# Deferring the stores of the first batch's fc weight sums, and finishing the last projection quarter in two separately stored halves

A Trainium2 kernel in Tile, reviewed for correctness before it was run.

## The reference

~~~python
import numpy as np
import jax
import jax.numpy as jnp
def _softmax(x, axis=-1):
    return jax.nn.softmax(x, axis=axis)
def _gelu(x):
    return jax.nn.gelu(x, approximate=True)
def _silu(x):
    return jax.nn.silu(x)
def _sigmoid(x):
    return jax.nn.sigmoid(x)
def _layernorm(x, axis=-1, eps=1e-05):
    m = jnp.mean(x, axis=axis, keepdims=True)
    v = jnp.var(x, axis=axis, keepdims=True)
    return (x - m) / jnp.sqrt(v + eps)
def _scatter_add(tgt, idx, src, axis=0):
    return tgt.at[idx].add(src)
def _segment_sum(src, seg, n):
    return jax.ops.segment_sum(src, seg, n)
kernel_name = 'mk_xattn_seq_d1_seqx_r4_95ed9b'
def setup_inputs(seed: int=0):
    np.random.seed(seed)
    _w = jnp.asarray
    def _rec_inputs():
        import jax
        import jax.numpy as jnp
        _rk = jax.random.key(seed)
        x = 7.22e-05 + 1 * jax.random.normal(jax.random.fold_in(_rk, 1), (4, 512, 512), jnp.float32)
        _lenS = 512 - jax.random.randint(jax.random.fold_in(_rk, 7), (4,), 0, max(1, 512 // 4) + 1, jnp.int32)
        _lenS2 = 512 - jax.random.randint(jax.random.fold_in(_rk, 8), (4,), 0, max(1, 512 // 4) + 1, jnp.int32)
        _ctx_2048P = jax.random.normal(jax.random.fold_in(_rk, 11), (4, 16, 512), jnp.float32)
        _ctx_2048c = jax.random.dirichlet(jax.random.fold_in(_rk, 511), 0.3 * jnp.ones((16,), jnp.float32), (4, 512))
        _ctx_2048t = jnp.einsum('bsk,bkd->bsd', _ctx_2048c, _ctx_2048P)
        _ctx_2048t = _ctx_2048t * jax.lax.rsqrt(jnp.mean(jnp.square(_ctx_2048t)) + 1e-12) * 0.953939
        ctx_2048 = 2.81802e-05 + 1.00001 * (_ctx_2048t + 0.3 * jax.random.normal(jax.random.fold_in(_rk, 611), (4, 512, 512), jnp.float32))
        _validS = jnp.arange(512)[None, :] < _lenS[:, None]
        _validS2 = jnp.arange(512)[None, :] < _lenS2[:, None]
        _causal = jnp.tril(jnp.ones((512, 512), dtype=bool))
        mask_BxS2_bf1 = jnp.ones((4, 512), dtype=bool)
        return (x, ctx_2048, mask_BxS2_bf1)
    x, ctx_2048, mask_BxS2_bf1 = _rec_inputs()
    def _L0_xattn_setup():
        import jax, jax.numpy as jnp
        import numpy as np
        D = 512
        H = 16
        HD = D // H
        INNER = 4 * D
        EPS = 1e-05
        def layer_norm(x, w, b):
            mu = jnp.mean(x, axis=-1, keepdims=True)
            var = jnp.mean(jnp.square(x - mu), axis=-1, keepdims=True)
            return (x - mu) * jax.lax.rsqrt(var + EPS) * w + b
        key = jax.random.key(seed)
        ks = jax.random.split(key, 12)
        B, LQ, LK = (4, 256, 512)
        std = 0.02
        inp = {'hidden_states': jax.random.normal(ks[0], (B, LQ, D), jnp.float32), 'encoder_hidden_states': jax.random.normal(ks[1], (B, LK, D), jnp.float32), 'encoder_attention_mask': jnp.ones((B, LK), dtype=bool), 'ln1_w': jnp.ones((D,), jnp.float32), 'ln1_b': jnp.zeros((D,), jnp.float32), 'q_w': jax.random.normal(ks[2], (D, D), jnp.float32) * std, 'q_b': jnp.zeros((D,), jnp.float32), 'k_w': jax.random.normal(ks[3], (D, D), jnp.float32) * std, 'k_b': jnp.zeros((D,), jnp.float32), 'v_w': jax.random.normal(ks[4], (D, D), jnp.float32) * std, 'v_b': jnp.zeros((D,), jnp.float32), 'cproj_w': jax.random.normal(ks[5], (D, D), jnp.float32) * std, 'cproj_b': jnp.zeros((D,), jnp.float32), 'ln2_w': jnp.ones((D,), jnp.float32), 'ln2_b': jnp.zeros((D,), jnp.float32), 'fc_w': jax.random.normal(ks[6], (D, INNER), jnp.float32) * std, 'fc_b': jnp.zeros((INNER,), jnp.float32), 'proj_w': jax.random.normal(ks[7], (INNER, D), jnp.float32) * std, 'proj_b': jnp.zeros((D,), jnp.float32)}
        return inp
    _L0_xattn_all = _L0_xattn_setup()
    _L0_xattn_in = {k: v for k, v in _L0_xattn_all.items() if k in ('ln1_w', 'ln1_b', 'q_w', 'q_b', 'k_w', 'k_b', 'v_w', 'v_b', 'cproj_w', 'cproj_b', 'ln2_w', 'ln2_b', 'fc_w', 'fc_b', 'proj_w', 'proj_b')}
    del _L0_xattn_all
    return {'x': x, 'ctx_2048': ctx_2048, 'mask_BxS2_bf1': mask_BxS2_bf1, 'L0_xattn_ln1_w': _L0_xattn_in['ln1_w'], 'L0_xattn_ln1_b': _L0_xattn_in['ln1_b'], 'L0_xattn_q_w': _L0_xattn_in['q_w'], 'L0_xattn_q_b': _L0_xattn_in['q_b'], 'L0_xattn_k_w': _L0_xattn_in['k_w'], 'L0_xattn_k_b': _L0_xattn_in['k_b'], 'L0_xattn_v_w': _L0_xattn_in['v_w'], 'L0_xattn_v_b': _L0_xattn_in['v_b'], 'L0_xattn_cproj_w': _L0_xattn_in['cproj_w'], 'L0_xattn_cproj_b': _L0_xattn_in['cproj_b'], 'L0_xattn_ln2_w': _L0_xattn_in['ln2_w'], 'L0_xattn_ln2_b': _L0_xattn_in['ln2_b'], 'L0_xattn_fc_w': _L0_xattn_in['fc_w'], 'L0_xattn_fc_b': _L0_xattn_in['fc_b'], 'L0_xattn_proj_w': _L0_xattn_in['proj_w'], 'L0_xattn_proj_b': _L0_xattn_in['proj_b']}
def reference(x, ctx_2048, mask_BxS2_bf1, L0_xattn_ln1_w, L0_xattn_ln1_b, L0_xattn_q_w, L0_xattn_q_b, L0_xattn_k_w, L0_xattn_k_b, L0_xattn_v_w, L0_xattn_v_b, L0_xattn_cproj_w, L0_xattn_cproj_b, L0_xattn_ln2_w, L0_xattn_ln2_b, L0_xattn_fc_w, L0_xattn_fc_b, L0_xattn_proj_w, L0_xattn_proj_b):
    import jax
    import jax.numpy as jnp
    def _L0_xattn_ref(hidden_states, encoder_hidden_states, encoder_attention_mask, ln1_w, ln1_b, q_w, q_b, k_w, k_b, v_w, v_b, cproj_w, cproj_b, ln2_w, ln2_b, fc_w, fc_b, proj_w, proj_b):
        import jax, jax.numpy as jnp
        import numpy as np
        D = 512
        H = 16
        HD = D // H
        INNER = 4 * D
        EPS = 1e-05
        def layer_norm(x, w, b):
            mu = jnp.mean(x, axis=-1, keepdims=True)
            var = jnp.mean(jnp.square(x - mu), axis=-1, keepdims=True)
            return (x - mu) * jax.lax.rsqrt(var + EPS) * w + b
        B, LQ, _ = hidden_states.shape
        LK = encoder_hidden_states.shape[1]
        residual = hidden_states
        x = layer_norm(hidden_states, ln1_w, ln1_b)
        q = (x @ q_w + q_b).reshape(B, LQ, H, HD).transpose(0, 2, 1, 3)
        k = (encoder_hidden_states @ k_w + k_b).reshape(B, LK, H, HD).transpose(0, 2, 1, 3)
        v = (encoder_hidden_states @ v_w + v_b).reshape(B, LK, H, HD).transpose(0, 2, 1, 3)
        scale = 1.0 / np.sqrt(HD).astype(np.float32)
        scores = jnp.einsum('bhqd,bhkd->bhqk', q, k) * scale
        mask = encoder_attention_mask[:, None, None, :]
        mask_value = jnp.finfo(scores.dtype).min
        scores = jnp.where(mask, scores, mask_value)
        attn = jax.nn.softmax(scores, axis=-1)
        out = jnp.einsum('bhqk,bhkd->bhqd', attn, v)
        out = out.transpose(0, 2, 1, 3).reshape(B, LQ, D)
        out = out @ cproj_w + cproj_b
        hidden = out + residual
        residual = hidden
        y = layer_norm(hidden, ln2_w, ln2_b)
        y = jax.nn.gelu(y @ fc_w + fc_b, approximate=True)
        y = y @ proj_w + proj_b
        return residual + y
    x = _L0_xattn_ref(x, ctx_2048, mask_BxS2_bf1, L0_xattn_ln1_w, L0_xattn_ln1_b, L0_xattn_q_w, L0_xattn_q_b, L0_xattn_k_w, L0_xattn_k_b, L0_xattn_v_w, L0_xattn_v_b, L0_xattn_cproj_w, L0_xattn_cproj_b, L0_xattn_ln2_w, L0_xattn_ln2_b, L0_xattn_fc_w, L0_xattn_fc_b, L0_xattn_proj_w, L0_xattn_proj_b)
    return x
_drawn_inputs = setup_inputs
def setup_inputs(seed=0):
    import zlib
    import numpy as np
    out = dict(_drawn_inputs(seed))
    spreads = {'L0_xattn_ln1_w': (1.0, 0.6),
     'L0_xattn_ln1_b': (0.0, 0.8),
     'L0_xattn_q_b': (0.0, 0.8),
     'L0_xattn_k_b': (0.0, 0.8),
     'L0_xattn_v_b': (0.0, 0.1),
     'L0_xattn_cproj_b': (0.0, 0.1),
     'L0_xattn_ln2_w': (1.0, 0.2),
     'L0_xattn_ln2_b': (0.0, 0.342),
     'L0_xattn_fc_b': (0.0, 0.1),
     'L0_xattn_proj_b': (0.0, 0.1)}
    factors = {'L0_xattn_q_w': 7.391, 'L0_xattn_k_w': 7.323}
    for name, (base, spread) in spreads.items():
        noise = np.random.default_rng([zlib.crc32(name.encode()), seed]).standard_normal(out[name].shape)
        drawn = base * np.exp(spread * noise) if base else spread * noise
        out[name] = jnp.asarray(drawn.astype(out[name].dtype))
    for name, factor in factors.items():
        out[name] = (out[name] * factor).astype(out[name].dtype)
    return out
~~~

## The kernel before

This version passed the check below.

Parts that the change does not touch are left out, as marked.

~~~python
from contextlib import ExitStack
import numpy as np
import concourse.bass as bass
import concourse.tile as tile
from concourse import mybir
from concourse.bass import ts
from concourse.masks import make_identity
from concourse._compat import with_exitstack
F32 = mybir.dt.float32
U8 = mybir.dt.uint8
AF = mybir.ActivationFunctionType
ALU = mybir.AluOpType
PSUM = bass.MemoryType.PSUM
FMAX = float(np.finfo(np.float32).max)
EPS = 1e-5
P = 128
B, L, D, H = 4, 512, 512, 16
HD = D // H
INNER = 4 * D
NT = L // P
ND = D // P
NG = ND
HG = H // NG
NF = INNER // P
NQ = 4
FQ = NF // NQ
NI = P // HD
NW = B * NG
SPLIT = 1
FIRST = 2
IN_G = (1, 3, 5, 7)
IN_XE = (25, 27, 29, 31)
SINGLE = 10
FOUND1, FOUND5, COPIED = ((0, 0),), ((0, 0), (0, 3)), ((0, 3),)
BY_ROW = ((1, 1), (1, 3))
BY_ACT = ((1, 2),)
NORM_ACT = BY_ACT + ((2, 0), (2, 1))
MW = 8
WARM = 9
PW = 2 * NT * HG * HD
LN1W, LN1B, QB, KB, LN2W, LN2B, FCB = 0, 4, 8, 12, 16, 20, 24
NVEC = 24 + NF
@with_exitstack
def xattn_block(ctx: ExitStack, tc: tile.TileContext, x, rawT, encT, mask, q_w, k_w, v_w, c_w, fc_w, p_w, vecs, rows, out):
    nc = tc.nc
    scale = float(np.float32(1.0) / np.sqrt(HD).astype(np.float32))
    def pools(stack, **bufs):
        return [stack.enter_context(tc.tile_pool(name=n, bufs=k)) for n, k in bufs.items()]
    const, keep, tiles, small = pools(ctx, const=1, keep=1, tiles=4, small=4)
    dram = ctx.enter_context(tc.tile_pool(name="dram", bufs=1, space=bass.MemoryType.DRAM))
    att = ctx.enter_context(ExitStack())
    one, two, five = pools(att, one=1, two=2, five=5)
    banks = [ctx.enter_context(tc.tile_pool(name=n, bufs=4, space=PSUM)) for n in ("ps_acc", "ps_last")]
    ctx.enter_context(tc.manual_schedule())
    ident = const.tile([P, P], F32, tag="ident", name="ident")
    vec = const.tile([P, NVEC], F32, tag="vec", name="vec")
    row = const.tile([P, 3, D], F32, tag="row", name="row")
    m8 = one.tile([P, L], U8, tag="m8", name="m8")
    nhalf = const.tile([P, NT], F32, tag="nhalf", name="nhalf")
    rn, rnT = (const.tile([P, HD], F32, tag=n, name=n) for n in ("rn", "rnT"))
    qb = const.tile([P, NG], F32, tag="qb", name="qb")
    wc = one.tile([P, ND, D], F32, tag="wc", name="wc")
    xe = one.tile([P, NI * (PW + 2 * HD)], F32, tag="xe", name="xe")
    gt = const.tile([P, NI * (PW + 2 * HD)], F32, tag="gt", name="gt")
    eT, xT = (xe[:, i * ND * L : (i + 1) * ND * L].rearrange("p (d l) -> p d l", d=ND) for i in range(2))
    gT = [gt[:, i * FQ * L : (i + 1) * FQ * L].rearrange("p (k l) -> p k l", k=FQ) for i in range(2)]
    pbt = const.tile([P, NF * D], F32, tag="pbt", name="pbt")
    ptt = const.tile([P, 3 * (NF // 2) * (D // 2)], F32, tag="ptt", name="ptt")
    pb = pbt.rearrange("p (c i n) -> p c i n", c=NF // 2, i=2)
    pt = ptt.rearrange("p (s c n) -> p s c n", s=3, c=NF // 2)
    ys = const.tile([P, 3, 2, L // 2], F32, tag="ys", name="ys")
    wsum = const.tile([P, 2, 3, 2, P], F32, tag="wsum", name="wsum")
    hid4 = const.tile([P, NT, D], F32, tag="hid4", name="hid4")
    hid2 = const.tile([P, 2, D], F32, tag="hid2", name="hid2")
# ... lines 75 to 90 left out
    S = {"gelu": [], "late": []}
    count = [0, 0, 0, 0, 0, 0]
    Q = [nc.sync]
    def acc_tile(name):
        n = count[5]
        count[5] += len(banks) > 1
        return banks[n // 4 % len(banks)].tile([P, D], F32, tag="acc", name=name)
    def ln_stat(key, t, src):
        if t == 0:
            S["mv", key] = small.tile([P, NT, 2], F32, tag="mv", name=f"mv{key[0]}_{key[1]}")
        st = small.tile([P, 6], F32, tag="st", name=f"st{key[0]}_{key[1]}_{t}")
        nc.vector.bn_stats(st, src)
        nc.vector.bn_aggr(S["mv", key][:, t, :], st)
    def ln_rs(key):
        ve = small.tile([P, NT], F32, tag="ve", name=f"ve{key[0]}_{key[1]}")
# ... lines 106 to 112 left out
        rs = small.tile([P, NT], F32, tag="rs", name=f"rs{key[0]}_{key[1]}")
        nc.gpsimd.tensor_tensor(rs, ve, nhalf, ALU.pow)
        S["rs", key] = rs
        if key in NORM_ACT:
            nm = small.tile([P, NT], F32, tag="nm", name=f"nm{key[0]}_{key[1]}")
# ... lines 118 to 144 left out
    def load_x(b):
        S["xn", b] = [tiles.tile([P, D], F32, tag="xn", name=f"xn1_{b}_{t}") for t in range(NT)]
# ... lines 147 to 157 left out
    def load_raw(b):
        S["xn", b] = [tiles.tile([P, L], F32, tag="xn", name=f"raw_{b}_{d}") for d in range(ND)]
        for d in range(ND):
            nc.sync.dma_start(out=S["xn", b][d], in_=rawT[b, ts(d, P), :])
    def store_rn(b):
        nc.vector.transpose(rnT, rn)
        d = S["rn", b] = dram.tile([2, L], F32, tag=f"rn{b}", name=f"rn{b}")
# ... lines 165 to 186 left out
    def make_mb(b):
        mb = one.tile([P, L], F32, tag="mb", name=f"mb_{b}")
# ... lines 189 to 191 left out
        S["mb", b] = mb
    def load_w(w, queue=None, names=("wk", "wq", "wv")):
        if w >= NW:
            return
# ... lines 196 to 223 left out
    def prep_v(w):
        b = w // NG
        v = five.tile([P, NT, P], F32, tag="v", name=f"v_{w}")
# ... lines 227 to 241 left out
    def prep_v_pair(w, later=False):
        pair = range(w, w + 2)
        for u in pair:
            S["v", u] = five.tile([P, NT, P], F32, tag="v", name=f"v_{u}")
# ... lines 246 to 268 left out
    def soften(w, qt, *heads):
        for h in heads:
            s = score_tile()
            mn = small.tile([P, 1], F32, tag="mn", bufs=2 * HG, name=f"mn_{w}_{qt}_{h}")
# ... lines 273 to 283 left out
    def block(w, half, fill, pairs, mid):
        q0, q1 = 2 * half, 2 * half + 1
        if half == 0:
            S["sums", w] = small.tile([P, NT, HG], F32, tag="sums", name=f"sums_{w}")
        tb = S["tb", w, half] = two.tile([P, NI, PW + 2 * HD], F32, tag="tb", name=f"tb_{w}_{half}")
# ... lines 289 to 298 left out
        rs = small.tile([P, 2, HG], F32, tag="rsum", name=f"rsum_{w}_{half}")
        nc.vector.reciprocal(rs, S["sums", w][:, 2 * half : 2 * half + 2, :])
        rr = one.tile([P, 2, HG, HD], F32, tag="rr", name=f"rr_{w}_{half}")
        nc.scalar.copy(rr, rs[:, :, :, None].broadcast_to([P, 2, HG, HD]))
        if not pairs:
            gelus()
# ... lines 305 to 307 left out
        )
        waiting.append((w, half))
        last = w == NW - 1 and half
        if last:
# ... lines 312 to 320 left out
    def exchange():
        while waiting and target(*waiting[0]) not in held:
            w, half = waiting.pop(0)
            held[target(w, half)] = w, half
            copies(w, half)
    def copies(w, half):
        tb, to = S["tb", w, half], target(w, half)
        if to == "pT":
            pT = one.tile([P, NI, PW + 2 * HD], F32, tag="pT", name=f"pT_{w}_{half}")
# ... lines 330 to 333 left out
        for d in range(1, NI):
            for i in (0, 2, 1, 3):
                j = (i + d) % NI
                nc.sync.dma_start(out=pT[ts(j, HD), i], in_=tb[ts(i, HD), j])
            if d == 1:
                between.pop((w, half), lambda: None)()
        S["pT", w, half] = pT
    def attend(w, half):
        b, g = divmod(w, NG)
        if g == 0 and half == 0:
            S["oT", b] = one.tile([P, NG, L], F32, tag="oT", name=f"oT_{b}")
# ... lines 345 to 365 left out
    def load_h(b, *ts_):
        if ("xa", b) not in S:
            S["xa", b] = dram.tile([L, D], F32, tag=f"xa{b}", name=f"xa{b}")
        for t in ts_:
            if b == B - 1:
                S["h", b, t] = k_q(t // 2, t % 2)
            else:
                S["h", b, t] = (
                    (hid2 if b else hid4)[:, t] if stays(b, t)
                    else tiles.tile([P, D], F32, tag="xn", name=f"h_{b}_{t}")
                )
            Q[0].dma_start(out=S["h", b, t], in_=x[b, ts(t, P), :])
            if stays(b, t):
                S["hid", b, t] = S["h", b, t]
    def c_bias(b):
        for t in range(NT):
            add_row(S["h", b, t], 0)
    def cproj(b, t):
# ... lines 384 to 388 left out
        if not stays(b, t):
            (nc.sync if b == B - 1 else nc.gpsimd).dma_start(out=S["xa", b][ts(t, P), :], in_=h)
    def cproj_last():
        b = B - 1
        wt, ot = (two.tile([P, NI, PW + 2 * HD], F32, tag="tb", name=n) for n in ("wct", "oTt"))
        wt, ot = (
            x.rearrange("p i n -> p (i n)")[:, : 8 * D].rearrange("p (n i f) -> p n i f", n=8, i=2) for x in (wt, ot)
        )
        a11, a21, a12, a22 = (S["oT", b][:, 2 * k : 2 * k + 2, ts(i, HL)] for k in range(2) for i in range(2))
        w11, w12, w21, w22 = (wc[:, 2 * k : 2 * k + 2, ts(j, HL)] for k in range(2) for j in range(2))
        t1, t2, t4, p1, u2, u3 = (wt[:, n] for n in range(6))
        s1, s2, s4 = (ot[:, n] for n in range(3))
        s3, t3 = a21, w12
        h = pbt[:, : NT * D].rearrange("p (t n) -> p t n", t=NT)
        q = {}
# ... lines 404 to 408 left out
        def join(engine, i, j, src):
            o = h[:, 2 * i : 2 * i + 2, ts(j, HL)]
            add(engine, o, src, o)
        def store(t):
            nc.sync.dma_start(out=S["xa", b][ts(t, P), :], in_=S["h", b, t])
        def one():
            b_sums(w11, w12, w21, w22, t1, t2, t3, t4)
            sub(s3, a11, a21)
        def two_():
            product(1, a11, w11)
            nc.scalar.copy(p1, q[1])
            product(2, a12, w21)
        def three():
            product(7, s3, t3)
        def sums():
            sub(s2, a22, s3)
            sub(s4, a12, s2)
            add(nc.vector, s1, s2, a11)
        def four():
            product(6, s2, t2)
            add(nc.vector, u2, q[6], p1)
            product(3, s4, w22)
            add(nc.vector, u3, q[7], u2)
            product(5, s1, t1)
# ... lines 433 to 437 left out
        def five_():
            product(4, a22, t4)
            join(nc.vector, 0, 1, q[3])
            join(nc.vector, 0, 1, q[5])
# ... lines 442 to 448 left out
    def load_xn(b):
        for t in range(NT):
            S["h", b, t] = tiles.tile([P, D], F32, tag="xn", name=f"hn_{b}_{t}")
            Q[0].dma_start(out=S["h", b, t], in_=S["xa", b][ts(t, P), :])
    def load_hid(b, ts_):
        for t in ts_:
            if ("hid", b, t) not in S:
                S["hid", b, t] = hid4[:, t]
            Q[0].dma_start(out=S["hid", b, t], in_=S["xa", b][ts(t, P), :])
        for t in ts_:
            add_row(S["hid", b, t], 1)
    def stat2(b, t):
        ln_stat((2, b), t, S["h", b, t])
    def norm2(b, t):
        h = S["h", b, t]
        y = tiles.tile([P, D], F32, tag="xn", name=f"xn2_{b}_{t}") if stays(b, t) else h
        S.setdefault(("yn", b), {})[t] = y
        ln_norm((2, b), t, y, h)
    def proj_bias(b):
        for t in range(NT):
            if stays(b, t):
                add_row(S["hid", b, t], 1)
    def ln2_turn(b, d):
        if d == 0:
            S["yT", b] = keep.tile([P, ND, L], F32, tag="yT", name=f"yT_{b}")
        ln_turn((2, b), d, S["yn", b], S["yT", b])
    def fcs(b, *cs):
        return [("fc", b, c) for c in cs]
    def pjs(b, q, *parts):
        return [("p", b, q, n) for n in parts or range(NT if b else 3)]
    products = fcs(0, 0, 1, 2, 3) + pjs(0, 0) + fcs(0, 4, 5) + pjs(0, 1) + fcs(0, 6, 7) + pjs(0, 2)
    products += fcs(SPLIT, 0) + pjs(0, 3, 0) + fcs(SPLIT, 1) + pjs(0, 3, 1, 2) + fcs(SPLIT, 2)
    products += fcs(SPLIT, 3) + pjs(SPLIT, 0) + pjs(SPLIT, 1)
    last_use, done = {}, 0
    for name, b, i, *_ in products:
# ... lines 484 to 488 left out
        last_use |= {(name, b, f): done - 1 for f in n}
    weights = [(*k, n, i % MW) for i, (k, n) in enumerate(last_use.items())]
    weights += [("p", SPLIT, FIRST * FQ + k, None, (len(weights) + k) % MW) for k in range(MW)]
    n = next(i for i, w in enumerate(weights) if w[:2] == ("p", SPLIT))
    weights[n : n + FQ] = weights[n + 2 : n + FQ] + weights[n : n + 2]
    free = [
        next((o[3] for o in reversed(weights[:i]) if o[4] == w[4]), -1) for i, w in enumerate(weights)
    ]
    def load_mlp(most=len(weights)):
        end = min(count[0] + most, len(weights))
        while count[0] < end and free[count[0]] < count[1]:
            name, b, f, _, n = weights[count[0]]
            w = mlp_w(n)
# ... lines 502 to 506 left out
    NP = NF // 2
    HL = L // 2
    def sub(o, x0, x1, engine=None):
        (engine or nc.vector).tensor_tensor(o, x0, x1, ALU.subtract)
    def add(engine, o, x0, x1):
        engine.tensor_tensor(o, x0, x1, ALU.add)
    def a_sums(a11, a12, a21, a22, s1, s2, s3, s4, engine=None):
        add(engine or nc.vector, s1, a21, a22)
        sub(s3, a11, a21, engine)
        sub(s2, s1, a11, engine)
        sub(s4, a12, s2, engine)
    def b_sums(b11, b12, b21, b22, t1, t2, t3, t4):
        sub(t1, b12, b11)
        sub(t2, b22, t1)
        sub(t3, b22, b12)
        sub(t4, b21, t2)
    def y_blocks(b):
        return [S["yT", b][:, 2 * k : 2 * k + 2, j * HL : (j + 1) * HL] for k in range(2) for j in range(2)]
    def y_sums(b):
        y11, y12, y21, y22 = y_blocks(b)
# ... lines 527 to 531 left out
    def acc_half(name):
        return acc_tile(name).rearrange("p (i l) -> p i l", i=2)
    def gelus(q=None):
        for item in list(S["gelu"]):
            if q in (None, item[0]):
                S["gelu"].remove(item)
                item[1]()
    def fc_seven(b, c, g, a, s, half, q=None):
        y11, t3, y21, y22 = y_blocks(b)
        t1, t2, t4 = (ys[:, i] for i in range(3))
        s1, s2, s3, s4 = s
        q1, q26 = (acc_half(f"{n}_{b}_{c}") for n in ("q1", "q26"))
        q57, q34 = (half(f"{n}_{b}_{c}") for n in ("q57", "q34"))
        p1 = small.tile([P, HL], F32, tag="p1", bufs=1, name=f"p1_{b}_{c}")
# ... lines 546 to 553 left out
        product(q26[:, 1], s2, t2)
        add(nc.vector, g[:, 0:4:3], q26, p1[:, None, :].broadcast_to([P, 2, HL]))
        product(q57[:, 1], s3, t3)
        product(q57[:, 0], s1, t1)
        u2 = g[:, 3:4]
        add(nc.vector, g[:, 1:3], q57, u2.broadcast_to([P, 2, HL]))
        add(nc.vector, g[:, 3], q57[:, 0], g[:, 2])
        product(q34[:, 0], s4, y22)
        product(q34[:, 1], a[1][:, 2:4], t4)
        add(nc.vector, g[:, 1:3], q34, g[:, 1:3])
        def gelu():
            for i in range(2):
                f = 2 * c + i
                h = g[:, 2 * i : 2 * i + 2]
                nc.scalar.activation(h, h, AF.Gelu_apprx_tanh, bias=vec[:, FCB + f : FCB + f + 1], scale=1.0)
        S["gelu"].append((q, gelu))
        if q is None:
            gelus()
    sums_dram = dram.tile([NP, P, 4, 2, P], F32, tag="ws", name="ws")
    fc_pairs = [(0, c) for c in range(NP)] + [(SPLIT, c) for c in range(FIRST * FQ // 2)]
    def raw_pair(b, c):
        return [S["fcw", b, 2 * c + i] for i in range(2)]
    def fc_sums(ahead=2):
        while count[3] < len(fc_pairs) and count[3] < count[4] + ahead:
            b, c = fc_pairs[count[3]]
            if ("fcw", b, 2 * c + 1) not in S:
                return
            x, y = raw_pair(b, c)
            s = wsum[:, count[3] % 2]
            a_sums(x[:, :2], x[:, 2:], y[:, :2], y[:, 2:], s[:, 0], s[:, 1], y[:, :2], s[:, 2], nc.gpsimd)
            if b == 0:
                nc.gpsimd.dma_start(out=sums_dram[c, :, :3], in_=s)
                nc.gpsimd.dma_start(out=sums_dram[c, :, 3], in_=y[:, :2])
            S["ws", b, c] = s[:, 0], s[:, 1], y[:, :2], s[:, 2]
            count[3] += 1
    def fc_by_pair(b, c):
        q, k = divmod(2 * c, FQ)
        fc_seven(b, c, gT[q % 2][:, k : k + 2, :], raw_pair(b, c), S["ws", b, c], acc_half, q % 2)
        count[1] += 2
        count[4] += 1
        if (b, c) != (SPLIT, 2):
            load_mlp()
    def proj_blocks(b, q):
        g = gT[q % 2]
        w = [pbt[:, n * D : (n + 2) * D].rearrange("p (k f) -> p k f", k=2) for n in
             (S.get(("pw", b, q * FQ + k), MW) for k in (0, 2))]
        a11, a21, a12, a22 = (g[:, 2 * k : 2 * k + 2, ts(i, HL)] for k in range(2) for i in range(2))
        w11, w12, w21, w22 = (w[k][:, :, ts(j, HL)] for k in range(2) for j in range(2))
        x, y = (
            ptt[:, n * D : (n + 1) * D].rearrange("p (k l) -> p k l", k=2)
            for n in ((10, 11) if (b, q) == (0, NQ - 1) else (3, 7))
        )
        return a11, a21, a12, a22, w11, w12, w21, w22, x, y
    def proj_sums(b, q, sides):
        a11, a21, a12, a22, w11, w12, w21, w22, x, y = proj_blocks(b, q)
        if "a" in sides:
            gelus(q % 2)
# ... lines 611 to 615 left out
        if "w" in sides:
            sub(w12, w22, w12, nc.gpsimd)
    def proj_whole(b, q, t):
        gelus(q % 2)
        acc = acc_tile(f"accp_{b}_{q}_{t}")
        for i in range(FQ):
# ... lines 622 to 625 left out
            )
        h = S["hid", b, t]
        nc.vector.tensor_tensor(h, acc, h, ALU.add)
        count[1] += 1
        load_mlp()
    def proj(b, q, part):
        if b:
            proj_whole(b, q, part)
            return
        a11, a21, a12, a22, w11, w12, w21, w22, x, y = proj_blocks(b, q)
        def product(name, a, w):
            o = acc_half(f"{name}_{b}_{q}")
# ... lines 638 to 641 left out
        def join(engine, i, j, src):
            h = hid4[:, 2 * i : 2 * i + 2, ts(j, HL)]
            add(engine, h, src, h)
        if part == 0:
# ... lines 646 to 650 left out
            sub(x, x, a11, nc.gpsimd)
            sub(y, w22, y, nc.gpsimd)
            if (b, q) in FOUND5:
                join(nc.vector, 0, 1, q5)
# ... lines 655 to 661 left out
        elif part == 1:
# ... lines 663 to 665 left out
            add(nc.vector, x, q7, y)
            late = () if (b, q) in FOUND1 else ((0, 0, w11),)
            if (b, q) not in FOUND5:
                late += (0, 1, a11), (1, 1, a11)
            for i, j, src in late:
                join(nc.gpsimd, i, j, src)
        else:
            q3 = product("q3j", a12, w22)
            copied = (b, q) in COPIED
            if copied:
                nc.scalar.copy(w22, q3)
            else:
                join(nc.vector, 0, 1, q3)
# ... lines 679 to 685 left out
            if copied:
                S["late"].append(lambda: (join(nc.gpsimd, 0, 1, w22), join(nc.gpsimd, 1, 0, w21)))
        count[1] += 1
        if (q, part) != (NQ - 1, 2):
            load_mlp()
    def store_out(b):
        for t in range(NT):
            nc.sync.dma_start(out=out[b, ts(t, P), :], in_=S["hid", b, t])
    wa = [gt[:, i * 2048 : i * 2048 + 1024].rearrange("p (i d f) -> p i d f", i=2, d=ND) for i in range(2)]
    ws = [gt[:, i * 2048 + 1024 : i * 2048 + 2048].rearrange("p (i k f) -> p i k f", i=4, k=2) for i in range(2)]
    def load_wa(c):
        nc.sync.dma_start(out=wa[c % 2][:, 0], in_=fc_w[:, 2 * c, :, :])
        nc.sync.dma_start(out=wa[c % 2][:, 1, 2:], in_=fc_w[:, 2 * c + 1, 2:, :])
        nc.sync.dma_start(out=ws[c % 2], in_=sums_dram[c])
    def p_sums(c):
        c = slice(c, c + 2)
        b11, b12, b21, b22 = (pb[:, c, k, j * HL : (j + 1) * HL] for k in range(2) for j in range(2))
        b_sums(b11, b12, b21, b22, pt[:, 0, c], pt[:, 1, c], b12, pt[:, 2, c])
    def last_mlps():
        last, = pools(ctx, last=1)
        ps_last = banks.pop()
        count[5] = 0
        ga = last.tile([P, NP, 2, L], F32, tag="ga", name="ga")
        gs = last.tile([P, 3, NP, HL], F32, tag="gs", name="gs")
        hl = last.tile([P, NT, D], F32, tag="hl", name="hl")
        for t in range(NT):
            S["hid", SPLIT + 1, t] = hl[:, t]
        p1p, u2p, u3p = (last.tile([P, 2, HL], F32, tag=n, name=n) for n in ("p1p", "u2p", "u3p"))
        p1s = last.tile([P, 2, P], F32, tag="p1s", name="p1s")
        tt = last.tile([P, 4, 3, NP // 2, P], F32, tag="tt", name="tt")
# ... lines 716 to 720 left out
            if i == 5:
                return S["more"]
            return [w_more[:, 4 * n : 4 * n + 4] if i == 4 else tt[:, i, n] for n in range(3)]
        def quarters(m):
            return [m[:, i * NP // 2 : (i + 1) * NP // 2, ts(j, P)] for i in range(2) for j in range(2)]
        def w_sums(i, w):
            w11, w12, w21, w22 = quarters(w)
            t1, t2, t4 = more(i)
            return [lambda o=o, x=x, y=y: sub(o, x, y) for o, x, y in (
                (t1, w12, w11), (t2, w22, t1), (w12, w22, w12), (t4, w21, t2)
            )]
        def x_sums(x, free):
            x11, x21, x12, x22 = quarters(x)
            s1, s2, s4 = free if isinstance(free, list) else quarters(free)[:3]
            add(nc.vector, s1, x21, x22)
            sub(s2, s1, x11)
            sub(x21, x11, x21)
            sub(s4, x12, s2, nc.gpsimd)
        def forty_nine(b, name, o, x, w, free, i, parts=None):
            x11, s3, x12, x22 = quarters(x)
            s1, s2, s4 = free if isinstance(free, list) else quarters(free)[:3]
            w11, t3, w21, w22 = quarters(w)
            t1, t2, t4 = more(i)
            r1, r26 = (acc_tile(f"{n}{name}_{b}").rearrange("p (i n) -> p i n", i=4) for n in ("r1", "r26"))
            r57, r34 = (
                half_tile(f"{n}{name}_{b}").rearrange("p i (j n) -> p (i j) n", j=2) for n in ("r57", "r34")
            )
            o = o.rearrange("p t (j n) -> p (t j) n", j=2)
            p1 = p1s[:, i % 2]
            def product(r, x, w):
                for c in range(NP // 2):
                    nc.tensor.matmul(r, x[:, c], w[:, c], start=(c == 0), stop=(c == NP // 2 - 1))
            product(r1[:, 0], x11, w11)
            nc.scalar.copy(p1, r1[:, 0])
            product(r26[:, 0], x12, w21)
            product(r26[:, 1], s2, t2)
            add(nc.vector, o[:, 0:4:3], r26[:, :2], p1[:, None, :].broadcast_to([P, 2, P]))
            product(r57[:, 1], s3, t3)
            product(r57[:, 0], s1, t1)
            add(nc.vector, o[:, 1:3], r57[:, :2], o[:, 3:4].broadcast_to([P, 2, P]))
            add(nc.vector, o[:, 3], r57[:, 0], o[:, 2])
            if parts:
                for n, h in enumerate(parts):
                    add(nc.vector, h, o[:, n], h)
            product(r34[:, 0], s4, w22)
            product(r34[:, 1], x22, t4)
            if parts:
                for n in (1, 2):
                    add(nc.vector, parts[n], r34[:, n - 1], parts[n])
                return
            add(nc.vector, o[:, 1:3], r34[:, :2], o[:, 1:3])
        def half_tile(name):
            return ps_last.tile([P, D], F32, tag="acc", name=name).rearrange("p (i l) -> p i l", i=2)
        def g_sums(c):
            c = slice(c, c + 2)
            a11, a12, a21, a22 = (ga[:, c, k, j * HL : (j + 1) * HL] for j in range(2) for k in range(2))
            a_sums(a11, a12, a21, a22, gs[:, 0, c], gs[:, 1, c], a21, gs[:, 2, c])
        def fc_pair(b, c):
            fc_seven(b, c, ga[:, c], [wa[c % 2][:, i] for i in range(2)],
                     [ws[c % 2][:, i] for i in (0, 1, 3, 2)], half_tile)
        def project(b, pairs, sums, turns, middle):
            g11, g12, g21, g22 = (ga[:, :, k, j * HL : (j + 1) * HL] for j in range(2) for k in range(2))
            b11, b12, b21, b22 = (pb[:, :, k, j * HL : (j + 1) * HL] for k in range(2) for j in range(2))
            t1, t2, t3, t4 = pt[:, 0], pt[:, 1], b12, pt[:, 2]
            s1, s2, s3, s4 = gs[:, 0], gs[:, 1], g21, gs[:, 2]
            def product(o, a, w, ts_=range(2)):
                for t in ts_:
                    for c in pairs:
                        nc.tensor.matmul(
                            o[:, t], a[:, c, ts(t, P)], w[:, c], start=(c == pairs[0]), stop=(c == pairs[-1])
                        )
            def hid(i, j, t):
                return S["hid", b, 2 * i + t][:, j * HL : (j + 1) * HL]
            def join(engine, i, j, src):
                for t in range(2):
                    add(engine, hid(i, j, t), src[:, t], hid(i, j, t))
            def store(i, j):
                for t in range(2):
                    nc.sync.dma_start(out=out[b, ts(2 * i + t, P), j * HL : (j + 1) * HL], in_=hid(i, j, t))
            q1 = acc_half(f"q1p_{b}")
            steps = [(t, c) for c_ in (pairs[:-1], pairs[-1:]) for t in range(2) for c in c_]
            for n, (t, c) in enumerate(steps):
                nc.tensor.matmul(
                    q1[:, t], g11[:, c, ts(t, P)], b11[:, c],
# ... lines 805 to 808 left out
            if b > SPLIT:
                x_sums(g12, x_more)
                x_sums(s4, g11)
                forty_nine(b, "2", u3p, g12, b21, x_more, 4)
                if b < B - 1:
                    load_wa(0)
# ... lines 815 to 819 left out
                x_sums(s2, g12)
                forty_nine(b, "3", u3p, s4, b22, g11, 0)
                join(nc.gpsimd, 0, 1, u3p)
                split(2)
                x_sums(s3, s4)
                forty_nine(b, "6", u2p, s2, t2, g12, 1)
                add(nc.vector, u2p, u2p, p1p)
                x_sums(s1, s2)
                split(4)
                forty_nine(b, "7", u3p, s3, t3, s4, 2)
                add(nc.vector, u3p, u3p, u2p)
                for i, j, src in ((0, 1, u2p), (1, 0, u3p), (1, 1, u3p)):
                    join(nc.gpsimd, i, j, src)
                x_sums(g22, s3)
                forty_nine(b, "5", p1p, s1, t1, s2, 3)
                join(nc.vector, 0, 1, p1p)
                join(nc.vector, 1, 1, p1p)
            else:
                q2 = acc_half(f"q2p_{b}")
                product(q2, g12, b21)
                turns()
                q3 = half_tile(f"q3p_{b}")
                product(q3, s4, b22)
                join(nc.vector, 0, 0, q2)
                join(nc.gpsimd, 0, 0, p1p)
                store(0, 0)
                q6 = acc_half(f"q6p_{b}")
                product(q6, s2, t2)
                add(nc.vector, u2p, q6, p1p)
                join(nc.vector, 0, 1, q3)
                q7 = half_tile(f"q7p_{b}")
                product(q7, s3, t3)
                add(nc.vector, u3p, q7, u2p)
                for i, j, src in ((0, 1, u2p), (1, 0, u3p), (1, 1, u3p)):
                    join(nc.gpsimd, i, j, src)
                q5 = half_tile(f"q5p_{b}")
                product(q5, s1, t1)
                join(nc.vector, 0, 1, q5)
                join(nc.vector, 1, 1, q5)
            store(0, 1)
            store(1, 1)
            if b > SPLIT:
                parts = [hid(1, 0, t)[:, ts(j, P)] for t in range(2) for j in range(2)]
                middle()
                forty_nine(b, "4", u2p, g22, t4, s3, 5, parts)
                for t in range(2):
                    nc.sync.dma_start(out=out[b, ts(2 + t, P), :HL], in_=hid(1, 0, t))
                return
            middle()
            q4 = half_tile(f"q4p_{b}"), acc_half(f"q4p_{b}")
            for t in range(2):
                product(q4[t], g22, t4, (t,))
                add(nc.vector, hid(1, 0, t), q4[t][:, t], hid(1, 0, t))
                nc.sync.dma_start(out=out[b, ts(2 + t, P), :HL], in_=hid(1, 0, t))
        half = FIRST * FQ // 2
        to_split = (
            w_sums(4, pb[:, :, 1, :HL]) + w_sums(0, pb[:, :, 1, HL:]) + w_sums(1, pt[:, 1])
            + w_sums(2, pb[:, :, 0, HL:]) + w_sums(3, pt[:, 0])
        )
        def split(n):
            for _ in range(min(n, len(to_split))):
                to_split.pop(0)()
        for b, pairs, new in (
            (SPLIT, range(half, NP), range(half)), (SPLIT + 1, range(NP), ()), (SPLIT + 2, range(NP), ())
        ):
            for c in pairs:
# ... lines 886 to 891 left out
                if new:
                    n = (c - half + 2) % half
                    for i in range(2):
                        nc.sync.dma_start(out=pb[:, n, i, :], in_=p_w[ts(2 * n + i, P), :])
                if c % 2 == 0 and c != pairs[0]:
                    g_sums(c - 2)
# ... lines 898 to 927 left out
    CHAIN, TURN = 3.4, 0.5
    def do(fn):
        return [(0.0, fn)]
    def next_(fn):
# ... lines 932 to 948 left out
    def inputs(b):
        ln = [(0.0, lambda part=part: ln1(b, part)) for part in range(3)]
        return do(lambda: load_x(b)), ln, turns1(b), do(lambda: load_enc(b))
    def run(work, budget=None):
        spent = 0.0
        while work and (budget is None or spent + work[0][0] / 2 <= budget):
            cost, fn = work.pop(0)
            fn()
            spent += cost
        return spent
    load_w(0, nc.sync, ("wk",))
    nc.scalar.dma_start(out=vec, in_=vecs)
    make_identity(nc, ident)
    nc.gpsimd.memset(nhalf, -0.5)
    nc.gpsimd.memset(rn, 0.0)
    load_enc(0)
    load_w(0, nc.sync, ("wv",))
    load_x(0)
    load_w(1, nc.sync, ("wk",))
    load_w(0, nc.sync, ("wq",))
    warm = acc_tile("warm")
    for _ in range(WARM):
        nc.tensor.matmul(warm[:, :P], ident, ident, start=True, stop=True)
    nc.sync.dma_start(out=row, in_=rows[None, :, :].broadcast_to([P, 3, D]))
    load_mask(0, nc.sync)
    load_w(1, nc.sync, ("wv", "wq"))
    for t in range(NT):
        nc.sync.dma_start(out=gt[:, ts(t, D)], in_=x[1, ts(t, P), :])
    for part in range(3):
        ln1(0, part)
# ... lines 979 to 982 left out
    load_h(0, *range(NT))
    nc.sync.dma_start(out=wc, in_=c_w)
    load_mlp()
    make_mb(0)
    nc.vector.tensor_scalar(qb, vec[:, QB : QB + NG], 0.0, -scale, ALU.add, ALU.mult)
# ... lines 988 to 995 left out
    ]
    def some(n):
        taken = []
        while n > 0:
            n -= 1 if mlp[0][0] == CHAIN else 2
            taken.append(mlp.pop(0))
        assert n == 0
        return taken
    def pre(b, q, sides="aw"):
        return do(lambda: proj_sums(b, q, sides))
    def hid_(b, *ts_):
        return do(lambda: load_hid(b, ts_))
    def h_(b, *ts_):
        return do(lambda: load_h(b, *ts_))
    def cb(b):
        return do(lambda: c_bias(b))
    def pb_(b):
        return do(lambda: proj_bias(b))
    def rs(b):
        return do(lambda: ln_rs((2, b)))
    def stat(b, *ts_):
        return do(lambda: [stat2(b, t) for t in ts_])
    def norm(b, *ts_):
        return do(lambda: [norm2(b, t) for t in ts_])
    ahead, mids, fills = {}, {}, {}
    def put(p, *work, before=(), mid=()):
# ... lines 1022 to 1028 left out
    k6, q6, v6 = A(6)
    put(0, [(CHAIN, lambda: prep_v(1)), v2], do(lambda: (load_raw(1), store_rn(1))), [k2])
    put(1, [k3, (0.0, lambda: prep_q(1)), (CHAIN, lambda: (prep_v(3), load_enc(1)))], next_(lambda: load_rn(1)))
    put(2, [q2], [q3], do(lambda: ln1_rows(1, 0, 1)))
    put(3, [k4], do(lambda: ln1_rows(1, 2, 3)), [v4])
    put(4, [k5, v5], do(lambda: ln1_affine(1)))
    put(5, [q4, q5])
    put(6, [k6, q6])
    x1, x2, x3, x4 = inputs(2)
    k, q, v = A(7)
    c, t2 = C(0), turns2(0)
    put(7, [v6, k], cb(0))
    put(8, x1, [q, v], x4)
    put(9, c[:1], do(lambda: attend(3, 1)), x2[:2], c[1:2], x2[2:], stat(0, 0), c[2:3], stat(0, 1),
        c[3:], stat(0, 2), x3, stat(0, 3), rs(0))
    k, q, v = A(8)
    put(10, [k], norm(0, 0, 1), [v], norm(0, 2, 3), do(fc_sums), [q], t2)
    k, q, v = A(9)
    put(11, [k, v], some(2), pb_(0), mid=do(lambda: y_sums(0)))
    x1, x2, x3, x4 = inputs(3)
    put(12, [q], some(2))
    k, q, v = A(10)
    put(13, [k], some(2))
    put(14, [q], some(2), x1, pre(0, 0))
    put(15, some(1), x2[:1], V(10, True), x2[1:2], do(lambda: load_raw(3)), some(2), do(lambda: (store_rn(3), load_rn(3))))
    k, q, v = A(11)
    put(16, do(lambda: ln1_rows(3, *range(ND))), [k, q], some(2), h_(1, 0, 1))
    put(17, next_(lambda: ln1_affine(3)), h_(1, 2, 3), x4, cb(1), C(1))
    k, q, v = A(12)
    put(18, [q], some(2), pre(0, 1))
    k12 = k
    k, q, v = A(13)
    put(19, [k12], some(1), [q], stat(1, 0, 1))
    put(20, [k], some(2))
    put(21, V(12), stat(1, 2, 3), rs(1), some(2))
    k, q, v = A(14)
    t2 = turns2(1)
    put(22, [k, q], norm(1, 0, 1), some(2), norm(1, 2, 3), pre(0, 2))
    k15, q15, _ = A(15)
    put(23, some(1), [k15], t2, pb_(1), h_(2, 2, 3, 0, 1))
    c = C(2)
    put(24, [q15], cb(2), V(14), do(lambda: y_sums(SPLIT)))
    put(25, c[:3], pre(0, 3, "a"), some(1))
    put(26, c[3:], do(lambda: attend(12, 0)), pre(0, 3, "w"), some(1))
    put(27, some(3))
    put(28, some(3))
    put(29, some(1), do(lambda: (fc_sums(), S["late"].pop()())), some(2), do(lambda: (store_out(0), load_mlp())))
    between[14, 1] = lambda: load_mlp(2)
    put(30, some(3), mid=hid_(1, 2, 3))
    put(31, some(3))
    due = {p: (p - 2,) for p in range(10, 2 * NW)}
    due |= {p: (p - 3,) for p in range(3, 9)} | {9: (6,), 26: ()}
    for p in range(2 * NW):
        w, half = divmod(p, 2)
        if half == 0 and w and w % NG == 0:
            make_mb(w // NG)
        run(ahead[p])
        for pair in due.get(p, ()):
            attend(*divmod(pair, 2))
        if p > 10:
            fc_sums(1 if p == 29 else 2)
        while held_back:
            held_back.pop(0)()
        def fill(n, work=fills[p]):
            if n or not work or work[0][0] <= CHAIN:
                run(work, CHAIN if n < 2 else None)
        block(w, half, fill, any(cost > CHAIN for cost, _ in fills[p]), mids[p])
    gelus()
    first_c = FIRST * FQ // 2
    load_h(B - 1, *range(NT))
    run(stat(2, 0, 1))
    attend(NW - 1, 0)
    c = cproj_last()
    c[0]()
    run(some(2) + do(c[1]) + stat(2, 2, 3) + rs(2) + cb(B - 1) + norm(2, 0, 1) + some(1) + do(c[2]))
    load_wa(first_c)
    attend(NW - 1, 1)
    c[3]()
    run(mlp)
    c[4]()
# ... lines 1109 to 1115 left out
def kernel(**inputs):
# ... lines 1117 to 1143 left out
    args = [
        nc.dram_tensor(n, v.shape, mybir.dt.from_np(v.dtype), kind="ExternalInput").ap() for n, v in arrays.items()
    ]
    args.append(nc.dram_tensor("out_dram", (B, L, D), F32, kind="ExternalOutput").ap())
# ... lines 1148 to 1152 left out
~~~

## The change

The combined fc weight blocks that GpSimd computes for batch 0 are kept in DRAM for the later batches. Their stores are now queued in `S["late"]` and issued by `late()` at chosen points of the block loop. At the tail, `forty_nine` with `parts` gets a PSUM tile of its own for the last product and calls `ready(t)` per row tile. The first half of the output can then be stored while the second is still being computed.

~~~diff
--- before.py
+++ after.py
@@ -581,12 +581,17 @@
             x, y = raw_pair(b, c)
             s = wsum[:, count[3] % 2]
             a_sums(x[:, :2], x[:, 2:], y[:, :2], y[:, 2:], s[:, 0], s[:, 1], y[:, :2], s[:, 2], nc.gpsimd)
             if b == 0:
-                nc.gpsimd.dma_start(out=sums_dram[c, :, :3], in_=s)
-                nc.gpsimd.dma_start(out=sums_dram[c, :, 3], in_=y[:, :2])
+                S["late"].append(lambda: (
+                    nc.gpsimd.dma_start(out=sums_dram[c, :, :3], in_=s),
+                    nc.gpsimd.dma_start(out=sums_dram[c, :, 3], in_=y[:, :2]),
+                ))
             S["ws", b, c] = s[:, 0], s[:, 1], y[:, :2], s[:, 2]
             count[3] += 1
+    def late():
+        while S["late"]:
+            S["late"].pop(0)()
     def fc_by_pair(b, c):
         q, k = divmod(2 * c, FQ)
         fc_seven(b, c, gT[q % 2][:, k : k + 2, :], raw_pair(b, c), S["ws", b, c], acc_half, q % 2)
         count[1] += 2
@@ -735,9 +740,9 @@
             add(nc.vector, s1, x21, x22)
             sub(s2, s1, x11)
             sub(x21, x11, x21)
             sub(s4, x12, s2, nc.gpsimd)
-        def forty_nine(b, name, o, x, w, free, i, parts=None):
+        def forty_nine(b, name, o, x, w, free, i, parts=None, ready=None):
             x11, s3, x12, x22 = quarters(x)
             s1, s2, s4 = free if isinstance(free, list) else quarters(free)[:3]
             w11, t3, w21, w22 = quarters(w)
             t1, t2, t4 = more(i)
@@ -759,16 +764,22 @@
             product(r57[:, 0], s1, t1)
             add(nc.vector, o[:, 1:3], r57[:, :2], o[:, 3:4].broadcast_to([P, 2, P]))
             add(nc.vector, o[:, 3], r57[:, 0], o[:, 2])
             if parts:
-                for n, h in enumerate(parts):
-                    add(nc.vector, h, o[:, n], h)
+                r4 = half_tile(f"r4{name}_{b}").rearrange("p i (j n) -> p (i j) n", j=2)
+                for n in (0, 1):
+                    add(nc.vector, parts[n], o[:, n], parts[n])
+                product(r34[:, 0], s4, w22)
+                add(nc.vector, parts[1], r34[:, 0], parts[1])
+                ready(0)
+                for n in (2, 3):
+                    add(nc.vector, parts[n], o[:, n], parts[n])
+                product(r4[:, 0], x22, t4)
+                add(nc.vector, parts[2], r4[:, 0], parts[2])
+                ready(1)
+                return
             product(r34[:, 0], s4, w22)
             product(r34[:, 1], x22, t4)
-            if parts:
-                for n in (1, 2):
-                    add(nc.vector, parts[n], r34[:, n - 1], parts[n])
-                return
             add(nc.vector, o[:, 1:3], r34[:, :2], o[:, 1:3])
         def half_tile(name):
             return ps_last.tile([P, D], F32, tag="acc", name=name).rearrange("p (i l) -> p i l", i=2)
         def g_sums(c):
@@ -860,11 +871,12 @@
             store(1, 1)
             if b > SPLIT:
                 parts = [hid(1, 0, t)[:, ts(j, P)] for t in range(2) for j in range(2)]
                 middle()
-                forty_nine(b, "4", u2p, g22, t4, s3, 5, parts)
-                for t in range(2):
-                    nc.sync.dma_start(out=out[b, ts(2 + t, P), :HL], in_=hid(1, 0, t))
+                forty_nine(
+                    b, "4", u2p, g22, t4, s3, 5, parts,
+                    lambda t: nc.sync.dma_start(out=out[b, ts(2 + t, P), :HL], in_=hid(1, 0, t)),
+                )
                 return
             middle()
             q4 = half_tile(f"q4p_{b}"), acc_half(f"q4p_{b}")
             for t in range(2):
@@ -1048,9 +1060,9 @@
     x1, x2, x3, x4 = inputs(3)
     put(12, [q], some(2))
     k, q, v = A(10)
     put(13, [k], some(2))
-    put(14, [q], some(2), x1, pre(0, 0))
+    put(14, [q], some(2), x1, pre(0, 0), do(late))
     put(15, some(1), x2[:1], V(10, True), x2[1:2], do(lambda: load_raw(3)), some(2), do(lambda: (store_rn(3), load_rn(3))))
     k, q, v = A(11)
     put(16, do(lambda: ln1_rows(3, *range(ND))), [k, q], some(2), h_(1, 0, 1))
     put(17, next_(lambda: ln1_affine(3)), h_(1, 2, 3), x4, cb(1), C(1))
@@ -1071,9 +1083,9 @@
     put(25, c[:3], pre(0, 3, "a"), some(1))
     put(26, c[3:], do(lambda: attend(12, 0)), pre(0, 3, "w"), some(1))
     put(27, some(3))
     put(28, some(3))
-    put(29, some(1), do(lambda: (fc_sums(), S["late"].pop()())), some(2), do(lambda: (store_out(0), load_mlp())))
+    put(29, some(1), do(lambda: (fc_sums(), late())), some(2), do(lambda: (store_out(0), load_mlp())))
     between[14, 1] = lambda: load_mlp(2)
     put(30, some(3), mid=hid_(1, 2, 3))
     put(31, some(3))
     due = {p: (p - 2,) for p in range(10, 2 * NW)}
@@ -1086,8 +1098,10 @@
         for pair in due.get(p, ()):
             attend(*divmod(pair, 2))
         if p > 10:
             fc_sums(1 if p == 29 else 2)
+            if p != 14:
+                late()
         while held_back:
             held_back.pop(0)()
         def fill(n, work=fills[p]):
             if n or not work or work[0][0] <= CHAIN:
~~~

## The check

The check is the build for the chip, then a run in the instruction-level simulator with its race detector on. The run must end, and the outputs must be finite and agree with the reference within bounds. The ways it can end:

A. it passes
B. a data race: two accesses to the same memory (SBUF, PSUM or DRAM) that nothing orders, a PSUM bank conflict among them
C. a semaphore race: a wait that different increments can meet, or an increment or clear that is not ordered with a wait and can change what the wait sees
D. deadlock or hang: instructions wait on each other for ever, whether the build finds the cycle, the simulator stops, or the run times out
E. NaN or inf turns up in an output or on the way
F. wrong values: finite, but they differ from the reference by more than the check allows
G. a read of memory that was never written or still holds another tile's data, or an access out of bounds
H. the build refuses the kernel: no space, an operand or instruction that the hardware rules do not allow, or a check of the builder such as low-precision accumulation
I. the chip stops the program with an error

## The review, before the run

**Deferred stores in `fc_sums` (least trusted).** The lambda is created inside `while count[3] < len(fc_pairs) and count[3] < count[4] + ahead:`. It names `c`, `s` and `y`, which are locals of `fc_sums` and are rebound on every trip. Python reads them when the lambda runs, so every lambda from one call sees the values of that call's last trip. The old code issued the DMAs inside the trip, so this did not matter.

How many trips does each call make?
- **p = 10.** `do(fc_sums)` runs with `ahead=2`, `count[3]=0` and `count[4]=0`. The early `load_mlp()` has filled all `MW = 8` slots, because `free` is -1 for the first eight weights, and those are fc weights 0 to 7. The call therefore makes two trips, for pairs 0 and 1. Two lambdas are queued, and the cells end as `c=1`, `s=wsum[:, 1]` and `y` of pair 1.
- **p = 11.** `fc_sums(2)` does nothing (2 < 2 is false). `late()` then runs both lambdas, and both write `sums_dram[1]` with pair 1's data. Nothing writes `sums_dram[0]`.
- **p = 12 onward.** `some(2)` takes one fc pair, so `count[4]` grows by at most one between calls. Pairs 2 to 7 each get a call with a single trip, and their lambdas keep the right `c`. The pair at p = 14 is stored by `do(late)` at the end of the fill.

If pair 1's weights had not been loaded at p = 10, `b, c = fc_pairs[count[3]]` would still move `c` to 1 before the `return`. Row 0 would be missed in that case too.

**Is row 0 read?** Yes. `last_mlps` runs batches `SPLIT + 1` and `SPLIT + 2` over `range(NP)`, and `load_wa(0)` issues `nc.sync.dma_start(out=ws[c % 2], in_=sums_dram[c])`. Batch 1 uses only pairs 4 to 7 there, so batches 2 and 3 are the ones hit. Batch 0 and the first half of batch 1 take their sums from SBUF through `S["ws", b, c]`, which is bound eagerly and is correct.

The row is a DRAM tile region with no writer, and the simulator fills such memory with NaN. Row 0 holds all four of `s1`, `s2`, `s4` and `s3`. The NaN enters `fc_seven` as matmul operands, passes the gelu and spreads through the projection sum into every output of batches 2 and 3. Tile has no missing dependency to report, since no write exists. The duplicate writes of row 1 carry the same bytes and are tracked as write after write.

**Buffer reuse behind the deferral.** `wsum` has two slots. Pairs 0 and 1 would be stored at p = 11, before pair 2 overwrites slot 0 at p = 12. `late()` at p = 11 also comes before the fill that runs fc pair 0 and reloads its weight slots. At p = 14, pair 4 is in slot 0 while fc pair 3 reads slot 1. These are safe.

**The other user of `S["late"]`.** The `COPIED` lambda is appended by `proj(0, 3, 2)` at p = 29 and drained in the same fill. It closes over locals of one `proj` call that are not rebound. The local `late` in `proj` does not disturb the new outer function.

**`forty_nine` with `parts`.** `parts` is ordered (t, j). Parts 0 and 1 get `o[:, 0]` and `o[:, 1]`, and part 1 gets `r34[:, 0]`, before `ready(0)`. Parts 2 and 3 get their terms, and part 2 gets `r4[:, 0]`, before `ready(1)`. The sums equal the old ones.

`r4` is a third `ps_last` tile besides `r57` and `r34`, against four buffers, and earlier tiles have already been consumed in program order. The last product now starts in its own bank, so PE can write while VectorE reads `r34`. Shapes `[P, 4, 128]` match. Only the `b > SPLIT` path passes `parts`, and it always passes `ready`.

**Build.** Operands, dtypes and engines of the moved instructions are unchanged, and nothing new exceeds space.

The failure could be named for the unwritten read itself. Because this unwritten DRAM row is filled with NaN, the non-finite value is the likelier first report.

Chances: A 3%, B 1%, C 1%, D 1%, E 52%, F 5%, G 35%, H 1%, I 1%.

Forecast: E.

## The result

The version produced NaN or inf.

~~~text
NonfiniteError: ws_103 has 131072 nan elements, 100%
~~~

## The repair

A later version passed the same check. Against the failing version:

~~~diff
--- before.py
+++ after.py
@@ -576,19 +576,19 @@
     def fc_sums(ahead=2):
         while count[3] < len(fc_pairs) and count[3] < count[4] + ahead:
             b, c = fc_pairs[count[3]]
             if ("fcw", b, 2 * c + 1) not in S:
                 return
             x, y = raw_pair(b, c)
             s = wsum[:, count[3] % 2]
             a_sums(x[:, :2], x[:, 2:], y[:, :2], y[:, 2:], s[:, 0], s[:, 1], y[:, :2], s[:, 2], nc.gpsimd)
             if b == 0:
-                S["late"].append(lambda: (
+                S["late"].append(lambda c=c, s=s, y=y: (
                     nc.gpsimd.dma_start(out=sums_dram[c, :, :3], in_=s),
                     nc.gpsimd.dma_start(out=sums_dram[c, :, 3], in_=y[:, :2]),
                 ))
             S["ws", b, c] = s[:, 0], s[:, 1], y[:, :2], s[:, 2]
             count[3] += 1
     def late():
         while S["late"]:
             S["late"].pop(0)()
     def fc_by_pair(b, c):
~~~

## Why

**The fault.** `fc_sums` queues a closure in a loop and lets it read loop variables later:

`S["late"].append(lambda: (nc.gpsimd.dma_start(out=sums_dram[c, :, :3], in_=s), nc.gpsimd.dma_start(out=sums_dram[c, :, 3], in_=y[:, :2])))`

(The lines are joined here.) The names `c`, `s` and `y` are locals of one `fc_sums` call. Each trip of the `while` rebinds them, and the lambda looks them up only when `late()` runs it. The old code issued both DMAs inside the trip.

**Order of events.**
1. `put(10, ...)` contains `do(fc_sums)`, with `ahead=2` and no earlier visible call. `count[3]` and `count[4]` are 0. Eight weight slots (`MW = 8`) can be filled early, because `free` is -1 for the first eight weights; the first four fc pairs use eight weights.
2. The call runs for pair 0 and pair 1 and queues two lambdas. It ends with `c` = 1, `s` = `wsum[:, 1]` and `y` of pair 1.
3. `late()` is called only for `p > 10`. At p = 11, `fc_sums(2)` tests 2 < 2 and makes no trip, and then `late()` runs both lambdas. Both write `sums_dram[1]`, and nothing writes `sums_dram[0]`.
4. Each later call that queues a store makes one trip, since `count[4]` has moved on by one pair, so its lambda keeps the right row.
5. `load_wa(0)` reads the row: `nc.sync.dma_start(out=ws[c % 2], in_=sums_dram[c])`.

**The message.** One row of `dram.tile([NP, P, 4, 2, P], ...)` has 128 × 4 × 2 × 128 = 131072 elements, the reported count. "100%" means that no element of the row held a number. The tile was named `ws`. The SBUF destination is a view of the tile `gt`, so the name points to the DRAM row itself and not to a product computed from it.

**The repair.** The only line that differs is `S["late"].append(lambda c=c, s=s, y=y: (`. Default arguments are evaluated when the lambda is made, so each closure keeps its own pair. All three names are needed. By the code, binding `c` alone would put pair 1's sums in row 0 and give finite wrong values (not run).

This cures the fault: the row is really written, with pair 0's data. It does not merely hide the NaN. At p = 11, `late()` comes before the fill that runs fc pair 0 and before pair 2 takes `wsum[:, 0]`, so the sources are still intact.

**What has nothing to do with it.** The passing version keeps the new `r4` tile, `ready(0)` and `ready(1)`, the early stores of the last output quarter, the `late()` calls in the block loop, `do(late)` at p = 14 and the drain at p = 29. The closure that `proj` adds to the same list is also unchanged, and binds names that one call sets once.

**Not settled.** The message does not print the row index; row 0 follows from counting trips. The suffix in `ws_103` is not explained by anything shown. Which batch's `load_wa(0)` raised the error is not shown either, because some of the lines that call it are left out.

## On a chip

It would do harm on a chip as well: no instruction writes `sums_dram[0]`, so `load_wa(0)` would fetch whatever that DRAM region held and use it as weight sums for the fc products of batches 2 and 3. This rests on the kernel's code; what the bytes would be, and how far the outputs would be off, is not run.

## The review in hindsight

The review found the fault and the letter. The deciding step was to ask when the lambda reads its names ("Python reads them when the lambda runs") and then to count trips per call. Only the p = 10 call makes two trips before any drain, so only row 0 is lost. Checking that row 0 has a reader, in `load_wa(0)`, completed the case.

It also closed the other half of the change correctly: the `forty_nine` rewrite is in the version that passed.

One detail was later in the chain than the tool's report. The review followed the NaN into `fc_seven` and on to the outputs, while the message names the DRAM tile `ws` with one whole row of NaN. The check objected at the row and not at a product formed from it. The review did say that an unwritten read and a non-finite value were two names for the same event, and chose between them on the NaN fill.

## What to carry to other kernels

When a change turns an instruction issued inside a loop into a closure that is run later, list every name in the closure and check whether the loop rebinds it before the closure runs; bind such names as default arguments. Count the trips of each call: a closure queue can be right for every call that makes one trip and wrong only for the first call, which makes two. For a region written row by row, check that each row a later load reads has a writer, because a missing write leaves no dependency behind. Comparing the element count in a NaN report with the shape of one slice helps to show which access was hit.
